# A change to a kernel

A Trainium2 kernel in raw Bass. Each change is traced through the code before it is run; then its result is given, and at the end why.

## The inputs

From the reference program:

~~~python
kernel_name = 'mk_cond_resid_d2_seqx_r8_3fe478'
~~~

The reference program's inputs, by name, type and shape:

~~~text
x: float32 [8, 128, 128]
itok_B_0_8: int32 [8]
itok_B_0_2: int32 [8]
L0_cond_W1: float32 [10, 128, 32]
L0_cond_b1: float32 [10, 32]
L0_cond_W2: float32 [10, 32, 128]
L0_cond_b2: float32 [10, 128]
L0_cond_gamma: float32 [10, 128]
L0_cond_beta: float32 [10, 128]
L1_cond_expert_wi: float32 [4, 128, 512]
L1_cond_expert_wo: float32 [4, 512, 128]
L1_cond_share_wi: float32 [3, 128, 512]
L1_cond_share_wo: float32 [3, 512, 128]
L1_cond_gate_vecs: float32 [3, 4]
L1_cond_gate_w1: float32 [512, 128]
L1_cond_gate_w2: float32 [128, 4]
~~~

## The kernel

This version passes the check below. Parts that the changes do not touch are left out, as marked.

~~~python
from contextlib import ExitStack
import concourse.bass as bass
from concourse import mybir
def conditional_residual_mlps(
    nc: bass.Bass,
    x: bass.AP,
    language: bass.AP,
    kind: bass.AP,
    W1: bass.AP,
    b1: bass.AP,
    W2: bass.AP,
    b2: bass.AP,
    gamma: bass.AP,
    beta: bass.AP,
    expert_wi: bass.AP,
    expert_wo: bass.AP,
    share_wi: bass.AP,
    share_wo: bass.AP,
    gate_vecs: bass.AP,
    gate_w1: bass.AP,
    gate_w2: bass.AP,
    out: bass.AP,
):
# ... lines 24 to 26 left out
    ALU = mybir.AluOpType
    ACT = mybir.ActivationFunctionType
    AX = mybir.AxisListType
    B, S, D = x.shape
    L, _, A = W1.shape
    E, _, F = expert_wi.shape
    SH = share_wi.shape[0]
    T = gate_vecs.shape[0]
    G = SH + 1
    P = 128
    HB = P // A
    NH = B // HB
    HT = HB * S
    FC = F // P
    M = SH + E
    EPS = 1e-5
    assert S == P and D == P and HT == 512 and E == T + 1 and NH == 2 and FC == 4
    ALL, PARTS = None, (0, 1)
    SIZES = (2, 3, 4)
    SLOT_OF = [(par, i) for par in range(2) for i in range(len(SIZES))]
    SLOTS = len(SLOT_OF)
    RUNS = ([("shared", 0, m, ALL) for m in range(SH - 1)]
# ... lines 49 to 51 left out
    SETS, RING = SH + SLOTS, 4
    BUFS = SH + RING
    NQ, NK = 2 * len(SIZES), B + 1
    STEPS = {0: {3: 3, 4: 3, 5: -3, 6: 3}, 1: {0: 1, 2: 1, 3: -2, 4: 4, 5: 1, 6: -2, 7: 1}, 2: {0: 4, 4: -4},
             3: {1: -2, 3: 2, 5: -2, 6: 2, 8: -2}, 4: {3: -2, 4: 2, 6: -2}, 5: {4: -2}}
    UNITS = [(r, c) for r in range(len(RUNS)) for c in range(FC)]
    FIRST_SLOT, END_SLOT = SH - 1, SH - 1 + SLOTS
    LAST = len(RUNS) - 1
    GATE_RUN = LAST - SH
    WARM = 8
    NBUF = 3
    AHEAD = NBUF - 1
    PAIR = 2
    PAIRS = B // PAIR
    GATES = [END_SLOT * FC + 6, (GATE_RUN + 1) * FC + 1]
    BY_POOL = (0, 1)
    MIXTURE_AT = [[(4 + i, i % G, 2 + i // G) for i in range(2 * G)],
                  [(4, 0, HB), (5, 0, HB + 1), (6, 1, HB), (7, 1, HB + 1), (9, 2, HB), (10, 2, HB + 1)]]
    E_AT = {(FIRST_SLOT + 3) * FC + 2 + b: [b] for b in range(B)}
    O_AT = {END_SLOT * FC + 2: [0, 1], END_SLOT * FC + 3: [2, 3], END_SLOT * FC + 4: [4]}
    O_AT.update({END_SLOT * FC + b: [b] for b in range(HB + 1, B)})
    SET_ORDER = [0, 1] + list(range(SH, SETS)) + [2]
    HIGH_AT = {2: [(3, 0)], 3: [(3, 1)], 6: [(4, 0)], 7: [(4, 1)], 9: [(5, 0)], 10: [(5, 1)]}
    for n, w in enumerate(SET_ORDER[5:]):
        HIGH_AT.update({(n + 3) * FC: [(w, 0)], (n + 3) * FC + 2: [(w, 1)]})
    RESULTS = {10: 0, 12: 1}
    ctx = ExitStack()
    with ctx:
        def sb(name, shape, dt=f32):
            return ctx.enter_context(nc.sbuf_tensor(name, shape, dt))
        def sem(name):
            return ctx.enter_context(nc.semaphore(name))
        x_in = sb("x_in", [P, B, D])
        lang_p = sb("lang_p", [P, B], i32)
        kind_p = sb("kind_p", [P, B], i32)
        W1s = sb("W1s", [P, B, A])
        W2z = sb("W2z", [P, NH, HB, D])
        b1_l = sb("b1_l", [L, A])
        par_l = sb("par_l", [L, 3, D])
        gv = sb("gv", [P, T, E])
        gw1 = sb("gw1", [P, G, D])
        gw2 = sb("gw2", [P, G])
        w_raw = sb("w_raw", [P, 2, BUFS, F])
        ident = sb("ident", [P, P])
        ones = sb("ones", [P, P])
        lang_no = sb("lang_no", [L, 1])
        one = sb("one", [1, 2])
        lang_f = sb("lang_f", [L, B])
        onehot = sb("onehot", [L, B])
        b1_c = sb("b1_c", [P, NH])
        cols_c = sb("cols_c", [P, 2, B])
        warm = sb("warm", [P, HT], mybir.dt.bfloat16)
        xT = sb("xT", [P, B * S])
        ha = sb("ha", [P, NH, S])
        xT_beta = sb("xT_beta", [P, B * S])
        z = sb("z", [P, B, D])
# ... lines 108 to 132 left out
        N_TAB = B + 2 * NQ
# ... lines 134 to 138 left out
        es = sb("es", [P, 2, B, S])
        gprod = sb("gprod", [P, NH, HB, G])
        gmax = sb("gmax", [P, NH, HB])
        ge = sb("ge", [P, NH, HB, G])
        gsum = sb("gsum", [P, NH, HB])
        grec = sb("grec", [P, NH, HB])
        g = sb("g", [P, NH, HB, G])
        prod = sb("prod", [P, G, S])
        prod2 = sb("prod2", [P, G // 2, S])
        prod1 = sb("prod1", [P, PAIR, S])
        comb = sb("comb", [P, B, S])
        o_sb = sb("o_sb", [P, B, D])
        bank = [ctx.enter_context(nc.psum_tensor(f"bank{n}", [P, 512], f32)) for n in range(8)]
        h_ps = bank[0:NBUF]
        b1_ps = bank[1]
        cols_ps = bank[0]
        acc = bank[3:5]
        xt_ps = [bank[5], bank[3]]
        w1_ps = bank[6]
        y_ps = [bank[7], bank[4], bank[5], bank[7]]
        zt_ps = [bank[1:3], [bank[6], bank[5]]]
        gh_ps = bank[6]
        gl_ps = gh_ps[:, P:]
        last_acc = bank[7]
        t_ps = [bank[5], bank[5], bank[0], bank[1]]
        s_lang, s_kind, s_b1in, s_par, s_gv, s_gate = (
            sem(n) for n in ("s_lang", "s_kind", "s_b1in", "s_par", "s_gv", "s_gate"))
        s_x = [sem(f"s_x_half{h}") for h in range(NH)]
        s_w1 = [sem(f"s_w1_half{h}") for h in range(NH)]
        s_w2 = [sem(f"s_w2_half{h}") for h in range(NH)]
        s_wi = [sem(f"s_wi{w}") for w in range(SETS)]
        s_wo = [sem(f"s_wo{w}") for w in range(SETS)]
        s_ident = sem("s_ident")
        s_gb = sem("s_gb")
        s_ones = sem("s_ones")
        s_langno = sem("s_langno")
        s_zero = sem("s_zero")
        s_onehot = sem("s_onehot")
        s_warm = sem("s_warm")
        s_one = sem("s_one")
        s_cols = sem("s_cols")
        s_colsc = sem("s_colsc")
        s_b1c = sem("s_b1c")
        s_b1p = sem("s_b1p")
        s_xt = sem("s_xt")
        s_xtc = [sem(f"s_xtc_half{h}") for h in range(NH)]
        s_ve = sem("s_ve")
        s_h0 = sem("s_h0")
        s_h0a = sem("s_h0a")
        s_y = sem("s_y")
        s_xb = sem("s_xb")
        s_stat = sem("s_stat")
# ... lines 191 to 227 left out
        def half(h):
            return slice(h * HB, (h + 1) * HB)
        def cols(h):
            return slice(h * HT, (h + 1) * HT)
        def seq(b):
            return slice(b * S, (b + 1) * S)
        def pair(n):
            return slice(n * PAIR * S, (n + 1) * PAIR * S)
        def on_all(row):
            return row.rearrange("(a b) -> a b", a=1).to_broadcast([P, B])
        def set_of(r):
            return RUNS[r][2] if RUNS[r][0] == "shared" else r - FIRST_SLOT + SH
        def buf(w):
            return w if w < SH else SH + (w - SH) % RING
        def place(k, what):
            return B + SLOTS * what + k
        def size(k):
            return SIZES[SLOT_OF[k][1]]
        def tokens(row, part):
            if part is ALL:
                return row
            n = S // len(PARTS)
            return row.rearrange("p (s t) -> p s t", t=S)[:, :, part * n:(part + 1) * n]
        def packed(row, r):
            run = RUNS[r]
            if run[0] == "shared":
                return row if run[3] is ALL else row[:, 0:HT // len(PARTS)].rearrange("p (s t) -> p s t", s=HB)
            return row[:, 0:size(run[1]) * S].rearrange("p (s t) -> p s t", t=S)
        def acc_of(r):
            if RUNS[r][0] != "shared":
                return packed(acc[r % 2][:, :], r)
            _, h, m, part = RUNS[r]
            return tokens((last_acc if part is not ALL and m == SH - 1 else acc[r % 2])[:, :], part)
        results = list(RESULTS.values()) + list(range(len(RESULTS), PAIRS))
        block = ctx.enter_context(nc.Block())
        def loaded(engine, name, row, tops):
            regs = [engine.alloc_register(f"{name}{n}") for n in range(len(tops))]
            engine.reg_load(regs, row)
            return [engine.snap(reg, min_val=0, max_val=top) for reg, top in zip(regs, tops)]
        def load_starts(engine):
            engine.wait_ge(s_tab, 1)
            return loaded(engine, "start", tab_i[0:1, place(0, 0):place(SLOTS, 0)], [B - size(k) for k in range(SLOTS)])
        def load_adapters(engine, h, js):
            first, last = h * HB + js[0], h * HB + js[-1]
            langs = loaded(engine, f"lang{first}_", lang_p[0:1, first:last + 1], [L - 1] * len(js))
            for j, lang in zip(js, langs):
                engine.dma_start(W1s[:, h * HB + j, :],
                                 W1[bass.ds(lang, 1), :, :].rearrange("l d a -> (l d) a")).then_inc(s_w1[h], 16)
            engine.wait_ge(s_zero, 1)
            for j, lang in zip(js, langs):
                engine.dma_start(W2z[A * j:A * j + A, h, j, :],
                                 W2[bass.ds(lang, 1), :, :].rearrange("l a d -> (l a) d")).then_inc(s_w2[h], 16)
        def load_wi(engine, w, src):
            if w >= SH + RING:
                engine.wait_ge(s_wl[w - RING], 2)
            engine.dma_start(w_raw[:, 0, buf(w), :], src).then_inc(s_wi[w], 16)
        def load_wo(engine, w, src):
            engine.dma_start(w_raw[:, 1, buf(w), :].rearrange("p (c d) -> p c d", d=D),
                             src.rearrange("(c p) d -> p c d", p=P)).then_inc(s_wo[w], 16)
        @block.sync
        def _(sp):
            sp.dma_start(lang_p[:, :], on_all(language)).then_inc(s_lang, 16)
            sp.dma_start(x_in[:, half(0), :], x[half(0), :, :].rearrange("b s d -> s b d")).then_inc(s_x[0], 16)
            sp.dma_start(kind_p[:, :], on_all(kind)).then_inc(s_kind, 16)
            sp.dma_start(x_in[:, half(1), :], x[half(1), :, :].rearrange("b s d -> s b d")).then_inc(s_x[1], 16)
            def load_slot(k):
                e = experts[k]
                load_wi(sp, SH + k, expert_wi[bass.ds(e, 1), :, :].rearrange("e d f -> (e d) f"))
                load_wo(sp, SH + k, expert_wo[bass.ds(e, 1), :, :].rearrange("e f d -> (e f) d"))
            sp.wait_ge(s_lang, 16)
            load_adapters(sp, 0, (0, 1))
            load_adapters(sp, 1, range(HB))
            load_wi(sp, 1, share_wi[1, :, :])
            load_wo(sp, 1, share_wo[1, :, :])
            sp.wait_ge(s_tab, 1)
            experts = loaded(sp, "expert", tab_i[0:1, place(0, 1):place(SLOTS, 1)], [E - 1] * SLOTS)
            for k in range(RING):
                load_slot(k)
            ranks = loaded(sp, "rank", tab_i[0:1, 0:B], [B - 1] * B)
            def placed(b):
                return xs[:, :, :, :].bitcast(f32)[:, bass.ds(ranks[b], 1), :, :]
            def given(b):
                return x1hl[:, b:b + 1, :, :].bitcast(f32)
            sp.wait_ge(s_x1h, PAIRS // 2)
            sp.wait_ge(s_x1l, PAIRS // 2)
            for b in range(HB):
                sp.dma_start(placed(b), given(b)).then_inc(s_xs, 16)
            for w in range(SH - 1, SH):
                load_wi(sp, w, share_wi[w, :, :])
                load_wo(sp, w, share_wo[w, :, :])
            sp.dma_start(gw1[:, :, :], gate_w1.rearrange("(i p) d -> p i d", p=P)).then_inc(s_gate, 16)
            sp.dma_start(gw2[:, :], gate_w2).then_inc(s_gate, 16)
            for k in range(RING, SLOTS):
                load_slot(k)
            sp.wait_ge(s_x1h, PAIRS)
            sp.wait_ge(s_x1l, PAIRS)
            for b in range(HB, B):
                sp.dma_start(given(b), placed(b)).then_inc(s_back, 16)
            for i, n in enumerate(results):
                b = slice(n * PAIR, (n + 1) * PAIR)
                sp.wait_ge(s_o, i + 1)
                sp.dma_start(out[b, :, :].rearrange("b s d -> s b d"), o_sb[:, b, :]).then_inc(s_store, 16)
            sp.wait_ge(s_store, 16 * PAIRS)
        @block.gpsimd
        def _(pool):
            chain = [0]
            def link(ins):
                chain[0] += 1
                ins.then_inc(s_pool, 1)
                pool.wait_ge(s_pool, chain[0])
            nc.gpsimd.iota(lang_no[:, :], pattern=[[0, 1]], base=0, channel_multiplier=1,
                           allow_small_or_imprecise_dtypes=True).then_inc(s_langno, 1)
            nc.gpsimd.iota(seq_no[:, :], pattern=[[1, NK]], base=0, channel_multiplier=0,
                           allow_small_or_imprecise_dtypes=True).then_inc(s_seqno, 1)
            link(nc.gpsimd.memset(ident[:, :], 0.0))
            nc.gpsimd.affine_select(out=ident[:, :], in_=ident[:, :], compare_op=ALU.not_equal, fill=1.0,
                                    base=0, pattern=[[-1, P]], channel_multiplier=1).then_inc(s_ident, 1)
            pool.dma_start(par_l[:, 0, :], b2).then_inc(s_par, 16)
# ... lines 346 to 354 left out
            for par in range(2):
                nc.gpsimd.memset(steps[:, par, len(SIZES):, 0:1], 2.0 + par).then_inc(s_steps, 1)
            def inverse_deviation(n):
                pool.wait_ge(s_ve, n + 1)
                b = slice(n * PAIR, (n + 1) * PAIR)
                nc.gpsimd.tensor_tensor(rstd[:, b], ve[:, b], minus_half[:, :], ALU.pow).then_inc(s_rstd, 1)
            def weights_low(w, ks=(0, 1)):
                for k in ks:
                    pool.wait_ge(s_wh[w], k + 1)
                    nc.gpsimd.tensor_tensor(wl[:, k, w, :], w_raw[:, k, buf(w), :],
                                            wh[:, k, w, :].bitcast(f32), ALU.subtract).then_inc(s_wl[w], 1)
            def sequence_weights():
                pool.wait_ge(s_tab, 1)
                pool.wait_ge(s_gvq, 2)
                link(nc.gpsimd.tensor_tensor(gq[:, :, :], gq[:, :, :], gm[:, :].unsqueeze(2).to_broadcast([P, T, E]),
                                             ALU.mult))
                for par, ts, e in ((0, slice(0, 1), 0), (0, slice(1, 3), 2), (1, slice(0, 2), 1), (1, slice(2, 3), 3)):
                    n = ts.stop - ts.start
                    link(nc.gpsimd.tensor_tensor(picked[:, par, ts, :], of_type[:, ts, :],
                                                 gq[:, ts, e:e + 1].to_broadcast([P, n, B]), ALU.mult))
                link(nc.gpsimd.tensor_tensor(w_seq[:, :, :], picked[:, :, 0, :], picked[:, :, 1, :], ALU.add))
                nc.gpsimd.tensor_tensor(w_seq[:, :, :], w_seq[:, :, :], picked[:, :, 2, :], ALU.add).then_inc(s_wseq, 1)
# ... lines 377 to 389 left out
            for b in BY_POOL:
                link(nc.gpsimd.tensor_tensor(prod[:, :, :], mix[:, :, seq(b)],
                                             g[:, 0, b, :].unsqueeze(2).to_broadcast([P, G, S]), ALU.mult))
                link(nc.gpsimd.tensor_tensor(prod2[:, :, :], prod[:, 0:2, :], prod[:, 2:4, :], ALU.add))
                link(nc.gpsimd.tensor_tensor(prod1[:, 0, :], prod2[:, 0, :], prod2[:, 1, :], ALU.add))
                nc.gpsimd.tensor_tensor(comb[:, b, :], prod1[:, 0, :], x1T[:, seq(b)], ALU.add).then_inc(s_part, 1)
            pool.wait_ge(s_g, 2)
            n, b, j = PAIRS - 1, slice(B - PAIR, B), slice(HB - PAIR, HB)
            pool.wait_ge(s_out, LAST - 1)
            link(nc.gpsimd.tensor_tensor(prod[:, :, :].rearrange("p (i b) s -> p i b s", i=2),
                                         mix[:, 0:2, pair(n)].rearrange("p i (b s) -> p i b s", s=S),
                                         g[:, 1, j, 0:2].rearrange("p b i -> p i b").unsqueeze(3)
                                         .to_broadcast([P, 2, PAIR, S]), ALU.mult))
            link(nc.gpsimd.tensor_tensor(prod2[:, :, :], prod[:, 0:2, :], prod[:, 2:4, :], ALU.add))
            link(nc.gpsimd.tensor_tensor(prod1[:, :, :], prod2[:, :, :],
                                         x1T[:, pair(n)].rearrange("p (b s) -> p b s", s=S), ALU.add))
            pool.wait_ge(s_out, LAST)
            link(nc.gpsimd.tensor_tensor(prod[:, 0:2, :], mix[:, 2, pair(n)].rearrange("p (b s) -> p b s", s=S),
                                         g[:, 1, j, 2:3].to_broadcast([P, PAIR, S]), ALU.mult))
            nc.gpsimd.tensor_tensor(comb[:, b, :], prod1[:, :, :], prod[:, 0:2, :], ALU.add).then_inc(s_part, 1)
        @block.scalar
        def _(act):
            act.wait_ge(s_one, 1)
            nc.scalar.activation(one[:, 1:2], one[:, 0:1], ACT.Exp)
            act.dma_start(b1_l[:, :], b1).then_inc(s_b1in, 16)
            act.wait_ge(s_lang, 16)
            load_adapters(act, 0, (2, 3))
            load_wi(act, 0, share_wi[0, :, :])
            load_wo(act, 0, share_wo[0, :, :])
            def add_beta(h, js=range(HB)):
                act.wait_ge(s_colsc, 1)
                if h == 0:
                    act.wait_ge(s_xtc[0], 1)
                for b in (h * HB + j for j in js):
                    nc.scalar.activation(xT_beta[:, seq(b)], xT[:, seq(b)], ACT.Identity,
                                         bias=cols_c[:, 1, b:b + 1]).then_inc(s_xb, 1)
            def adapter_relu(h):
                act.wait_ge(s_h0, h + 1)
                act.wait_ge(s_b1c, 1)
                nc.scalar.activation(ha[:, h, :], w1_ps[:, seq(h)], ACT.Relu, bias=b1_c[:, h:h + 1]).then_inc(s_h0a, 1)
            def x1_high(n):
                act.wait_ge(s_x1, n + 1)
                if n >= PAIRS // 2:
                    for b in range(n * PAIR, (n + 1) * PAIR):
                        ins = nc.scalar.activation(xs[:, bass.ds(ranks[b], 1), 0, :],
                                                   x1T[:, seq(b)].rearrange("p (a s) -> p a s", a=1), ACT.Copy)
                    ins.then_inc(s_x1h, 1)
                    return
                nc.scalar.activation(x1hl[:, n * PAIR:(n + 1) * PAIR, 0, :],
                                     x1T[:, pair(n)].rearrange("p (b s) -> p b s", s=S), ACT.Copy).then_inc(s_x1h, 1)
            def weights_high(w, k):
                act.wait_ge((s_wi, s_wo)[k][w], 16)
                nc.scalar.activation(wh[:, k, w, :], w_raw[:, k, buf(w), :], ACT.Copy).then_inc(s_wh[w], 1)
            def hidden_high(u):
                act.wait_ge(s_mm1, u + 1)
                if u >= NBUF:
                    act.wait_ge(s_mm2, u - NBUF + 1)
                r = UNITS[u][0]
                nc.scalar.activation(packed(hh[:, u % NBUF, :], r), packed(h_ps[u % NBUF][:, :], r),
                                     ACT.Relu).then_inc(s_hh, 1)
            def shared_output(r):
                _, h, m, part = RUNS[r]
                act.wait_ge(s_mm2, (r + 1) * FC)
                dst, src = tokens(mix[:, 1 + m, cols(h)], part), acc_of(r)
                if r == GATE_RUN:
                    dst, src = dst[:, :, 0], src[:, :, 0]
                nc.scalar.activation(dst, src, ACT.Copy).then_inc(s_out, 1)
            def slot_output(r):
                act.wait_ge(s_mm2, (r + 1) * FC)
                k = RUNS[r][1]
                if SLOT_OF[k][1]:
                    act.wait_ge(s_out, r)
                nc.scalar.activation(es[:, SLOT_OF[k][0], bass.ds(starts[k], size(k)), :], acc_of(r),
                                     ACT.Copy).then_inc(s_out, 1)
            def gate_exp(h):
                act.wait_ge(s_gd, h + 1)
                nc.scalar.activation(ge[:, h, :, :], ge[:, h, :, :], ACT.Exp).then_inc(s_ge, 1)
            def result(n):
                act.wait_ge(s_ot, results.index(n) + 1)
                nc.scalar.activation(o_sb[:, n * PAIR:(n + 1) * PAIR, :].rearrange("p b d -> p (b d)"),
                                     t_ps[n][:, 0:PAIR * S], ACT.Copy).then_inc(s_o, 1)
            def gate_vec_exp():
                act.wait_ge(s_gvq, 1)
                nc.scalar.activation(gq[:, :, :], gq[:, :, :], ACT.Exp).then_inc(s_gve, 1)
            adapter_relu(0)
            act.wait_ge(s_tab, 1)
            table = loaded(act, "table", tab_i[0:1, HB:place(SLOTS, 0)],
                           [B - 1] * HB + [B - size(k) for k in range(SLOTS)])
            ranks, starts = dict(zip(range(HB, B), table)), table[HB:]
            act.wait_ge(s_xt, 2)
            nc.scalar.activation(xT[:, cols(1)], xt_ps[1][:, :], ACT.Copy).then_inc(s_xtc[1], 1)
            weights_high(0, 0)
            add_beta(0)
            adapter_relu(1)
            x1_high(0)
            x1_high(1)
            weights_high(0, 1)
            act.wait_ge(s_xtc[1], 1)
            add_beta(1)
            for u, (r, c) in enumerate(UNITS):
                hidden_high(u)
                if u < 2:
                    weights_high(1, u)
# ... lines 493 to 498 left out
                if r and c == (2 if r <= FIRST_SLOT else 1):
                    if RUNS[r - 1][0] == "shared":
                        shared_output(r - 1)
                    else:
                        slot_output(r - 1)
                for h in range(NH):
                    if u == GATES[h] + 3:
                        gate_exp(h)
# ... lines 507 to 510 left out
        def _(dve):
            chain = [0]
            def link(ins):
                chain[0] += 1
                ins.then_inc(s_dve, 1)
                dve.wait_ge(s_dve, chain[0])
            nc.vector.memset(warm[:, :], 0.0).then_inc(s_warm, 1)
            nc.vector.memset(one[:, 0:1], 1.0).then_inc(s_one, 1)
            nc.vector.memset(W2z[:, :, :, :], 0.0).then_inc(s_zero, 1)
            nc.vector.memset(ones[:, :], 1.0).then_inc(s_ones, 1)
            dve.wait_ge(s_lang, 16)
            link(nc.vector.tensor_copy(lang_f[:, :], lang_p[0:L, :]))
            dve.wait_ge(s_langno, 1)
            nc.vector.tensor_scalar(onehot[:, :], lang_f[:, :], lang_no[:, :], None, ALU.is_equal).then_inc(s_onehot, 1)
            def tt(dst, a, b, op):
                link(nc.vector.tensor_tensor(dst, a, b, op))
            def stt(dst, a, scalar, b, op0, op1):
                link(nc.vector.scalar_tensor_tensor(out=dst, in0=a, scalar=scalar, in1=b, op0=op0, op1=op1))
            def total(dst, src):
                link(nc.vector.tensor_reduce(dst, src, AX.X, ALU.add))
            def one_seq(row):
                return row.rearrange("p (a s) -> p a s", a=1)
            def across(v, n):
                return v.unsqueeze(1).to_broadcast([P, n, v.shape[1]])
            def down(v, n):
                return v.unsqueeze(2).to_broadcast([P, v.shape[1], n])
            def sort_by_type():
                dve.wait_ge(s_kind, 16)
                dve.wait_ge(s_seqno, 1)
                no_b = seq_no[:, 0:B]
                link(nc.vector.tensor_copy(kind_f[:, :], kind_p[:, :]))
                tt(below[:, :, :], across(kind_f[:, :], 2), down(seq_no[:, 1:3], B), ALU.is_lt)
                total(split[:, :], below[:, :, :])
                tt(of_type[:, :, :], across(kind_f[:, :], T), down(seq_no[:, 0:T], B), ALU.is_equal)
                tt(reached[:, :, :], down(split[:, :], NK), across(seq_no[:, :], 2), ALU.is_ge)
                stt(key[:, :], kind_f[:, :], float(B), no_b, ALU.mult, ALU.add)
                tt(sq[:, :, :], across(key[:, :], B), down(key[:, :], B), ALU.is_lt)
                total(tab[:, 0:B], sq[:, :, :])
            def window_tables():
                dve.wait_ge(s_steps, sum(len(at) for at in STEPS.values()) + 2)
                tt(taken[:, :, :, :], steps[:, :, :, :], reached[:, :, :].unsqueeze(2).to_broadcast([P, 2, NQ, NK]),
                   ALU.mult)
                total(tab[:, B:].rearrange("p (w s i) -> p s w i", w=2, s=2),
                      taken[:, :, :, :].rearrange("p s (w i) k -> p s w i k", w=2))
                nc.vector.tensor_copy(tab_i[:, :], tab[:, :]).then_inc(s_tab, 1)
            def gate_vec_shift():
                dve.wait_ge(s_gv, 16)
                link(nc.vector.tensor_scalar(gv[:, :, :], gv[:, :, :], 10.0, None, ALU.mult))
                link(nc.vector.tensor_reduce(gm[:, :], gv[:, :, :], AX.X, ALU.max))
                nc.vector.tensor_tensor(gq[:, :, :], gv[:, :, :], gm[:, :].unsqueeze(2).to_broadcast([P, T, E]),
                                        ALU.subtract).then_inc(s_gvq, 1)
            def gate_vec_sum():
                dve.wait_ge(s_gve, 1)
                link(nc.vector.tensor_reduce(gs[:, :], gq[:, :, :], AX.X, ALU.add))
                nc.vector.reciprocal(gm[:, :], gs[:, :]).then_inc(s_gvq, 1)
            def load_ranks(lo, hi):
                dve.wait_ge(s_tab, 1)
                return dict(zip(range(lo, hi), loaded(dve, f"rank{lo}_", tab_i[0:1, lo:hi], [B - 1] * (hi - lo))))
            def norm_stats(n):
                dve.wait_ge(s_y, n + 1)
                for b in range(n * PAIR, (n + 1) * PAIR):
                    nc.vector.bn_stats(stats[:, b, :], y_ps[n][:, seq(b % PAIR)]).then_inc(s_stat, 1)
                for b in range(n * PAIR, (n + 1) * PAIR):
                    dve.wait_ge(s_stat, b + 1)
                    nc.vector.bn_aggr(mv[:, b, :], stats[:, b, :]).then_inc(s_mv, 1)
                dve.wait_ge(s_mv, PAIR * (n + 1))
                b = slice(n * PAIR, (n + 1) * PAIR)
                nc.vector.tensor_scalar(ve[:, b], mv[:, b, 1], EPS, None, ALU.add).then_inc(s_ve, 1)
            def norm_apply(n):
                dve.wait_ge(s_rstd, n + 1)
                for b in range(n * PAIR, (n + 1) * PAIR):
                    dve.wait_ge(s_mv, b + 1)
                    nc.vector.tensor_scalar(z[:, b, :], y_ps[n][:, seq(b % PAIR)], mv[:, b, 0:1], rstd[:, b:b + 1],
                                            ALU.subtract, ALU.mult).then_inc(s_z, 1)
            def x1_transposed(n):
                h, k = divmod(n, 2)
                dve.wait_ge(s_zt, n + 1)
                dve.wait_ge(s_xb, PAIR * (n + 1))
                for i in range(PAIR):
                    b = n * PAIR + i
                    ins = nc.vector.scalar_tensor_tensor(out=x1T[:, seq(b)], in0=zt_ps[h][k][:, seq(i)],
                                                         scalar=cols_c[:, 0, b:b + 1], in1=xT_beta[:, seq(b)],
                                                         op0=ALU.mult, op1=ALU.add)
                ins.then_inc(s_x1, 1)
            def x1_low(n):
                dve.wait_ge(s_x1h, n + 1)
                if n >= PAIRS // 2:
                    for b in range(n * PAIR, (n + 1) * PAIR):
                        place_b = bass.ds(ranks[b], 1)
                        ins = nc.vector.tensor_tensor(xs[:, place_b, 1, :], one_seq(x1T[:, seq(b)]),
                                                      xs[:, place_b, 0, :].bitcast(f32), ALU.subtract)
                    ins.then_inc(s_x1l, 1)
                    return
                b = slice(n * PAIR, (n + 1) * PAIR)
                nc.vector.tensor_tensor(x1hl[:, b, 1, :], x1T[:, pair(n)].rearrange("p (b s) -> p b s", s=S),
                                        x1hl[:, b, 0, :].bitcast(f32), ALU.subtract).then_inc(s_x1l, 1)
            def weights_low(m, k):
                dve.wait_ge(s_wh[m], k + 1)
                nc.vector.tensor_tensor(wl[:, k, m, :], w_raw[:, k, m, :], wh[:, k, m, :].bitcast(f32),
                                        ALU.subtract).then_inc(s_wl[m], 1)
            def hidden_low(u):
                dve.wait_ge(s_hh, u + 1)
                r = UNITS[u][0]
                nc.vector.scalar_tensor_tensor(out=packed(hl[:, u % NBUF, :], r),
                                               in0=packed(h_ps[u % NBUF][:, :], r), scalar=0.0,
                                               in1=packed(hh[:, u % NBUF, :].bitcast(f32), r), op0=ALU.max,
                                               op1=ALU.subtract).then_inc(s_hl, 1)
            def even_part(b):
                dve.wait_ge(s_out, FIRST_SLOT + len(SIZES))
                dve.wait_ge(s_wseq, 1)
                nc.vector.tensor_scalar(one_seq(mix[:, 0, seq(b)]), es[:, 0, bass.ds(ranks[b], 1), :],
                                        w_seq[:, 0, b:b + 1], None, ALU.mult).then_inc(s_ec_even, 1)
            def odd_part(b):
                dve.wait_ge(s_out, END_SLOT)
                dve.wait_ge(s_ec_even, b + 1)
                nc.vector.scalar_tensor_tensor(out=one_seq(mix[:, 0, seq(b)]), in0=es[:, 1, bass.ds(ranks[b], 1), :],
                                               scalar=w_seq[:, 1, b:b + 1], in1=one_seq(mix[:, 0, seq(b)]),
                                               op0=ALU.mult, op1=ALU.add).then_inc(s_ec, 1)
            def gate_products(h):
                dve.wait_ge(s_ga, h + 1)
                nc.vector.scalar_tensor_tensor(out=gprod[:, h, :, :],
                                               in0=gh_ps[:, 0:HB].unsqueeze(2).to_broadcast([P, HB, G]), scalar=0.0,
                                               in1=gw2[:, :].unsqueeze(1).to_broadcast([P, HB, G]), op0=ALU.max,
                                               op1=ALU.mult).then_inc(s_gp, 1)
            def gate_shift(h):
                dve.wait_ge(s_gl, h + 1)
                logits = gl_ps[:, 0:HB * G].rearrange("p (b g) -> p b g", g=G)
                link(nc.vector.tensor_reduce(gmax[:, h, :], logits, AX.X, ALU.max))
                nc.vector.tensor_tensor(ge[:, h, :, :], logits, gmax[:, h, :].unsqueeze(2).to_broadcast([P, HB, G]),
                                        ALU.subtract).then_inc(s_gd, 1)
            def gate_weights(h):
                dve.wait_ge(s_ge, h + 1)
                link(nc.vector.tensor_reduce(gsum[:, h, :], ge[:, h, :, :], AX.X, ALU.add))
                link(nc.vector.reciprocal(grec[:, h, :], gsum[:, h, :]))
                nc.vector.tensor_tensor(g[:, h, :, :], ge[:, h, :, :], grec[:, h, :].unsqueeze(2).to_broadcast([P, HB, G]),
                                        ALU.mult).then_inc(s_g, 1)
                dve.wait_ge(s_g, h + 1)
            done = {}
            def mixture_term(i, b):
                if b in done:
                    dve.wait_ge(s_dve, done[b])
                if i == 0:
                    dve.wait_ge(s_ec, b + 1)
                h, j = divmod(b, HB)
                ins = nc.vector.scalar_tensor_tensor(
                    out=comb[:, b, :], in0=mix[:, i, seq(b)] if h == 0 or i < G - 1 else last_acc[:, seq(j)],
                    scalar=g[:, h, j, i:i + 1], in1=comb[:, b, :] if i else x1T[:, seq(b)],
                    op0=ALU.mult, op1=ALU.add)
                if i == G - 1:
                    ins.then_inc(s_comb, 1)
                else:
                    chain[0] += 1
                    ins.then_inc(s_dve, 1)
                    done[b] = chain[0]
            dve.wait_ge(s_xt, 1)
            nc.vector.tensor_copy(xT[:, cols(0)], xt_ps[0][:, :]).then_inc(s_xtc[0], 1)
            dve.wait_ge(s_b1p, 1)
            nc.vector.tensor_copy(b1_c[:, :], b1_ps[:, 0:NH]).then_inc(s_b1c, 1)
            sort_by_type()
            window_tables()
            norm_stats(0)
            norm_stats(1)
            dve.wait_ge(s_cols, 1)
            nc.vector.tensor_copy(cols_c[:, :, :].rearrange("p n b -> p (n b)"), cols_ps[:, 0:2 * B]).then_inc(s_colsc, 1)
            norm_apply(0)
            norm_apply(1)
            dve.wait_ge(s_colsc, 1)
            x1_transposed(0)
            x1_transposed(1)
            x1_low(0)
            x1_low(1)
            norm_stats(2)
            norm_stats(3)
            for u, (r, c) in enumerate(UNITS):
                hidden_low(u)
# ... lines 686 to 704 left out
                for b in O_AT.get(u, ()):
                    odd_part(b)
                for h in range(NH):
                    if u == GATES[h] + 2:
                        gate_products(h)
# ... lines 710 to 712 left out
                    for at, i, b in MIXTURE_AT[h]:
                        if u == GATES[h] + at:
                            if h and i and b == HB:
                                dve.wait_ge(s_out, LAST - 2 + i)
                            mixture_term(i, b)
            dve.wait_ge(s_mm2, len(UNITS))
            for b in range(HB, B):
                if b == B - PAIR:
                    dve.wait_ge(s_part, len(BY_POOL) + 1)
                mixture_term(G - 1, b)
            dve.wait_ge(s_ot, PAIRS)
            dve.wait_ge(s_o, PAIRS - 1)
            nc.vector.tensor_copy(o_sb[:, B - PAIR:B, :].rearrange("p b d -> p (b d)"),
                                  t_ps[PAIRS - 1][:, 0:PAIR * S]).then_inc(s_o, 1)
        @block.tensor
        def _(pe):
            def transpose_x(h):
                pe.wait_ge(s_x[h], 16)
                for j in range(HB):
                    mm = nc.tensor.transpose(xt_ps[h][:, seq(j)], x_in[:, h * HB + j, :], ident[:, :])
                mm.then_inc(s_xt, 1)
            def adapter_in(h):
                pe.wait_ge(s_xtc[h], 1)
                pe.wait_ge(s_w1[h], 16 * HB)
                if h:
                    pe.wait_ge(s_h0a, h)
                for j in range(HB):
                    mm = nc.tensor.matmul(w1_ps[A * j:A * j + A, seq(h)], W1s[:, h * HB + j, :], xT[:, seq(h * HB + j)],
                                          start=True, stop=True, skip_group_check=True)
                mm.then_inc(s_h0, 1)
            def adapter_bias():
                for j in range(HB):
                    mm = nc.tensor.matmul(b1_ps[A * j:A * j + A, 0:NH], b1_l[:, :], onehot[:, j:B:HB],
                                          start=True, stop=True, skip_group_check=True)
                mm.then_inc(s_b1p, 1)
            def residual(n):
                if n == 2:
                    pe.wait_ge(s_xtc[0], 1)
                if n == 3:
                    pe.wait_ge(s_z, PAIR)
                nc.tensor.matmul(y_ps[n][:, pair(0)], ident[:, :], x_in[:, n * PAIR:(n + 1) * PAIR, :], start=True,
                                 stop=False, skip_group_check=True)
            def residual_bias(n):
                for i in range(PAIR):
                    b = n * PAIR + i
                    nc.tensor.matmul(y_ps[n][:, seq(i)], onehot[:, b:b + 1].to_broadcast([L, P]), par_l[:, 0, :],
                                     start=False, stop=False, skip_group_check=True)
            def adapter_out(h):
                pe.wait_ge(s_w2[h], 16 * HB)
                pe.wait_ge(s_h0a, h + 1)
                for k in range(2):
                    nc.tensor.matmul(y_ps[2 * h + k][:, pair(0)], ha[:, h, :], W2z[:, h, k * PAIR:(k + 1) * PAIR, :],
                                     start=False, stop=True, skip_group_check=True).then_inc(s_y, 1)
            def transpose_z(n):
                h, k = divmod(n, 2)
                pe.wait_ge(s_z, PAIR * (n + 1))
                if n == 2:
                    pe.wait_ge(s_h0a, 2)
                for i in range(PAIR):
                    mm = nc.tensor.transpose(zt_ps[h][k][:, seq(i)], z[:, n * PAIR + i, :], ident[:, :])
                mm.then_inc(s_zt, 1)
            def first_product(u):
                r, c = UNITS[u]
                run, w = RUNS[r], set_of(r)
                if c == 0 and r <= END_SLOT:
                    pe.wait_ge(s_wh[w], 1)
                    pe.wait_ge(s_wl[w], 1)
                if u == 0:
                    pe.wait_ge(s_x1h, PAIRS // 2)
                if run == ("slot", 0) and c == 0:
                    pe.wait_ge(s_xs, 16 * HB)
                    pe.wait_ge(s_x1h, PAIRS)
                    pe.wait_ge(s_x1l, PAIRS)
                if run == ("shared", 1, 0, PARTS[0]) and c == 0:
                    pe.wait_ge(s_back, 16 * HB)
                if u >= NBUF:
                    pe.wait_ge(s_hl, u - NBUF + 1)
                dst, chunk = packed(h_ps[u % NBUF][:, :], r), slice(c * P, (c + 1) * P)
                if run[0] == "slot":
                    high, low = (xs[:, bass.ds(starts[run[1]], size(run[1])), i, :] for i in range(2))
                else:
                    n = S // len(PARTS)
                    part = slice(0, S) if run[3] is ALL else slice(run[3] * n, (run[3] + 1) * n)
                    high, low = (x1hl[:, half(run[1]), i, part] for i in range(2))
                nc.tensor.matmul(dst, wh[:, 0, w, chunk], high, start=True, stop=False)
                nc.tensor.matmul(dst, wl[:, 0, w, chunk], high, start=False, stop=False)
                if u == 0:
                    pe.wait_ge(s_x1l, PAIRS // 2)
                nc.tensor.matmul(dst, wh[:, 0, w, chunk], low, start=False, stop=True).then_inc(s_mm1, 1)
            def second_product(u):
                r, c = UNITS[u]
# ... lines 804 to 809 left out
                if c == 0 and r >= 2:
                    pe.wait_ge(s_out, r - 1)
                nc.tensor.matmul(dst, wh[:, 1, w, chunk], hi, start=(c == 0), stop=False)
                nc.tensor.matmul(dst, wl[:, 1, w, chunk], hi, start=False, stop=False)
                pe.wait_ge(s_hl, u + 1)
                nc.tensor.matmul(dst, wh[:, 1, w, chunk], lo, start=False, stop=(c == FC - 1)).then_inc(s_mm2, 1)
            def gate_hidden(h):
                for i in range(G):
                    mm = nc.tensor.matmul(gh_ps[:, 0:HB], gw1[:, i, :], mix[:, i, cols(h)][:, 0:HT:S],
                                          start=(i == 0), stop=(i == G - 1))
                mm.then_inc(s_ga, 1)
            def gate_logits(h):
                pe.wait_ge(s_gp, h + 1)
                nc.tensor.matmul(gl_ps[:, 0:HB * G], ones[:, :], gprod[:, h, :, :].rearrange("p b g -> p (b g)"),
                                 start=True, stop=True).then_inc(s_gl, 1)
            def transpose_result(n):
                if n < PAIRS // 2 and results.index(n):
                    pe.wait_ge(s_o, results.index(n))
                for i in range(PAIR):
                    b, dst = n * PAIR + i, t_ps[n][:, seq(i)]
                    if b in BY_POOL:
                        pe.wait_ge(s_part, BY_POOL.index(b) + 1)
                    else:
                        pe.wait_ge(s_comb, b + 1 - len(BY_POOL))
                    mm = nc.tensor.transpose(dst, comb[:, b, :], ident[:, :])
                mm.then_inc(s_ot, 1)
            def raise_clock():
                for _ in range(WARM):
                    nc.tensor.matmul(acc[1][:, :], warm[:, 0:P], warm[:, :], start=True, stop=True)
            pe.wait_ge(s_warm, 1)
            raise_clock()
            pe.wait_ge(s_ident, 1)
            transpose_x(0)
            pe.wait_ge(s_onehot, 1)
            pe.wait_ge(s_b1in, 16)
            adapter_bias()
            residual(0)
            residual(1)
            pe.wait_ge(s_par, 16)
            residual_bias(0)
            adapter_in(0)
            residual_bias(1)
            adapter_out(0)
            transpose_x(1)
            pe.wait_ge(s_gb, 32)
            for n in (1, 2):
                mm = nc.tensor.matmul(cols_ps[:, (n - 1) * B:n * B], par_l[:, n, :], onehot[:, :],
                                      start=True, stop=True)
            mm.then_inc(s_cols, 1)
            residual(2)
            residual_bias(2)
            adapter_in(1)
            starts = load_starts(pe)
            transpose_z(0)
            residual(3)
            transpose_z(1)
            residual_bias(3)
            adapter_out(1)
            for u in range(AHEAD):
                first_product(u)
            for u, (r, c) in enumerate(UNITS):
                if u + AHEAD < len(UNITS):
                    first_product(u + AHEAD)
                for h in range(NH):
                    if u == GATES[h] + 1:
                        gate_logits(h)
                second_product(u)
                if u in (1, 2):
                    transpose_z(u + 1)
                for h in range(NH):
                    if u == GATES[h]:
                        pe.wait_ge(s_out, (END_SLOT + 1, GATE_RUN + 1)[h])
# ... lines 882 to 886 left out
                if u - GATES[0] in RESULTS:
                    transpose_result(RESULTS[u - GATES[0]])
            for n in range(PAIRS // 2, PAIRS):
                transpose_result(n)
_INS = ['x', 'itok_B_0_8', 'itok_B_0_2', 'L0_cond_W1', 'L0_cond_b1', 'L0_cond_W2', 'L0_cond_b2', 'L0_cond_gamma',
        'L0_cond_beta', 'L1_cond_expert_wi', 'L1_cond_expert_wo', 'L1_cond_share_wi', 'L1_cond_share_wo',
        'L1_cond_gate_vecs', 'L1_cond_gate_w1', 'L1_cond_gate_w2']
def kernel(**inputs):
# ... lines 895 to 897 left out
    from concourse.bass_utils import run_bass_kernel_spmd as _run
    nc = _bacc.Bacc("TRN2", target_bir_lowering=False, num_devices=1)
    arrays, args = {}, []
    for name in _INS:
        a = _np.ascontiguousarray(inputs[name])
        arrays[f"in_{name}_dram"] = a
        args.append(nc.dram_tensor(f"in_{name}_dram", a.shape, _mybir.dt.from_np(a.dtype), kind="ExternalInput").ap())
    shape = inputs['x'].shape
    args.append(nc.dram_tensor("out_0_dram", shape, _mybir.dt.from_np(_np.dtype('float32')),
# ... lines 907 to 911 left out
~~~

## The check

Each version is built for the chip and then run in the instruction-level simulator with its race detector on. The run must end, and the outputs must be finite and agree with the reference within bounds. A version can fail by a data race, a semaphore race, a deadlock, NaN or inf, wrong values, a read of memory that it has not written, or a refusal by the build. The simulator fills memory that was never written with NaN and refuses most reads of bytes that still belong to an earlier tile.

## Change 1, to the kernel above

~~~diff
--- before.py
+++ after.py
@@ -84,6 +84,7 @@
         x_in = sb("x_in", [P, B, D])
         lang_p = sb("lang_p", [P, B], i32)
         kind_p = sb("kind_p", [P, B], i32)
+        W1t = sb("W1t", [P, L, A])
         W1s = sb("W1s", [P, B, A])
         W2z = sb("W2z", [P, NH, HB, D])
         b1_l = sb("b1_l", [L, A])
@@ -164,8 +165,9 @@
         s_lang, s_kind, s_b1in, s_par, s_gv, s_gate = (
             sem(n) for n in ("s_lang", "s_kind", "s_b1in", "s_par", "s_gv", "s_gate"))
         s_x = [sem(f"s_x_half{h}") for h in range(NH)]
-        s_w1 = [sem(f"s_w1_half{h}") for h in range(NH)]
-        s_w2 = [sem(f"s_w2_half{h}") for h in range(NH)]
+        s_w1 = sem("s_w1")
+        s_w1c = [sem(f"s_w1c_half{h}") for h in range(NH)]
+        s_w2 = [sem(f"s_w2_pair{n}") for n in range(PAIRS)]
         s_wi = [sem(f"s_wi{w}") for w in range(SETS)]
         s_wo = [sem(f"s_wo{w}") for w in range(SETS)]
         s_ident = sem("s_ident")
@@ -267,16 +269,11 @@
         def load_starts(engine):
             engine.wait_ge(s_tab, 1)
             return loaded(engine, "start", tab_i[0:1, place(0, 0):place(SLOTS, 0)], [B - size(k) for k in range(SLOTS)])
-        def load_adapters(engine, h, js):
-            first, last = h * HB + js[0], h * HB + js[-1]
-            langs = loaded(engine, f"lang{first}_", lang_p[0:1, first:last + 1], [L - 1] * len(js))
-            for j, lang in zip(js, langs):
-                engine.dma_start(W1s[:, h * HB + j, :],
-                                 W1[bass.ds(lang, 1), :, :].rearrange("l d a -> (l d) a")).then_inc(s_w1[h], 16)
+        def load_adapters(engine, langs, h):
             engine.wait_ge(s_zero, 1)
-            for j, lang in zip(js, langs):
-                engine.dma_start(W2z[A * j:A * j + A, h, j, :],
-                                 W2[bass.ds(lang, 1), :, :].rearrange("l a d -> (l a) d")).then_inc(s_w2[h], 16)
+            for j in range(HB):
+                engine.dma_start(W2z[A * j:A * j + A, h, j, :], W2[bass.ds(langs[h * HB + j], 1), :, :]
+                                 .rearrange("l a d -> (l a) d")).then_inc(s_w2[(h * HB + j) // PAIR], 16)
         def load_wi(engine, w, src):
             if w >= SH + RING:
                 engine.wait_ge(s_wl[w - RING], 2)
@@ -288,6 +285,7 @@
         def _(sp):
             sp.dma_start(lang_p[:, :], on_all(language)).then_inc(s_lang, 16)
             sp.dma_start(x_in[:, half(0), :], x[half(0), :, :].rearrange("b s d -> s b d")).then_inc(s_x[0], 16)
+            sp.dma_start(W1t[:, :, :], W1.rearrange("l d a -> d l a")).then_inc(s_w1, 16)
             sp.dma_start(kind_p[:, :], on_all(kind)).then_inc(s_kind, 16)
             sp.dma_start(x_in[:, half(1), :], x[half(1), :, :].rearrange("b s d -> s b d")).then_inc(s_x[1], 16)
             def load_slot(k):
@@ -295,8 +293,11 @@
                 load_wi(sp, SH + k, expert_wi[bass.ds(e, 1), :, :].rearrange("e d f -> (e d) f"))
                 load_wo(sp, SH + k, expert_wo[bass.ds(e, 1), :, :].rearrange("e f d -> (e f) d"))
             sp.wait_ge(s_lang, 16)
-            load_adapters(sp, 0, (0, 1))
-            load_adapters(sp, 1, range(HB))
+            langs = loaded(sp, "lang", lang_p[0:1, :], [L - 1] * B)
+            load_adapters(sp, langs, 0)
+            load_wi(sp, 0, share_wi[0, :, :])
+            load_wo(sp, 0, share_wo[0, :, :])
+            load_adapters(sp, langs, 1)
             load_wi(sp, 1, share_wi[1, :, :])
             load_wo(sp, 1, share_wo[1, :, :])
             sp.wait_ge(s_tab, 1)
@@ -413,13 +414,16 @@
             nc.scalar.activation(one[:, 1:2], one[:, 0:1], ACT.Exp)
             act.dma_start(b1_l[:, :], b1).then_inc(s_b1in, 16)
             act.wait_ge(s_lang, 16)
-            load_adapters(act, 0, (2, 3))
-            load_wi(act, 0, share_wi[0, :, :])
-            load_wo(act, 0, share_wo[0, :, :])
+            langs = loaded(act, "lang", lang_p[0:1, :], [L - 1] * B)
+            def pick_adapters(h):
+                act.wait_ge(s_w1, 16)
+                for b in range(h * HB, (h + 1) * HB):
+                    nc.scalar.activation(W1s[:, b:b + 1, :], W1t[:, bass.ds(langs[b], 1), :],
+                                         ACT.Copy).then_inc(s_w1c[h], 1)
             def add_beta(h, js=range(HB)):
                 act.wait_ge(s_colsc, 1)
                 if h == 0:
-                    act.wait_ge(s_xtc[0], 1)
+                    act.wait_ge(s_xtc[0], 2)
                 for b in (h * HB + j for j in js):
                     nc.scalar.activation(xT_beta[:, seq(b)], xT[:, seq(b)], ACT.Identity,
                                          bias=cols_c[:, 1, b:b + 1]).then_inc(s_xb, 1)
@@ -471,7 +475,11 @@
             def gate_vec_exp():
                 act.wait_ge(s_gvq, 1)
                 nc.scalar.activation(gq[:, :, :], gq[:, :, :], ACT.Exp).then_inc(s_gve, 1)
+            pick_adapters(0)
+            act.wait_ge(s_xt, 1)
+            nc.scalar.activation(xT[:, pair(1)], xt_ps[0][:, pair(1)], ACT.Copy).then_inc(s_xtc[0], 1)
             adapter_relu(0)
+            pick_adapters(1)
             act.wait_ge(s_tab, 1)
             table = loaded(act, "table", tab_i[0:1, HB:place(SLOTS, 0)],
                            [B - 1] * HB + [B - size(k) for k in range(SLOTS)])
@@ -663,12 +671,12 @@
                     ins.then_inc(s_dve, 1)
                     done[b] = chain[0]
             dve.wait_ge(s_xt, 1)
-            nc.vector.tensor_copy(xT[:, cols(0)], xt_ps[0][:, :]).then_inc(s_xtc[0], 1)
+            nc.vector.tensor_copy(xT[:, pair(0)], xt_ps[0][:, pair(0)]).then_inc(s_xtc[0], 1)
             dve.wait_ge(s_b1p, 1)
             nc.vector.tensor_copy(b1_c[:, :], b1_ps[:, 0:NH]).then_inc(s_b1c, 1)
             sort_by_type()
+            norm_stats(0)
             window_tables()
-            norm_stats(0)
             norm_stats(1)
             dve.wait_ge(s_cols, 1)
             nc.vector.tensor_copy(cols_c[:, :, :].rearrange("p n b -> p (n b)"), cols_ps[:, 0:2 * B]).then_inc(s_colsc, 1)
@@ -732,8 +740,8 @@
                     mm = nc.tensor.transpose(xt_ps[h][:, seq(j)], x_in[:, h * HB + j, :], ident[:, :])
                 mm.then_inc(s_xt, 1)
             def adapter_in(h):
-                pe.wait_ge(s_xtc[h], 1)
-                pe.wait_ge(s_w1[h], 16 * HB)
+                pe.wait_ge(s_xtc[h], (2, 1)[h])
+                pe.wait_ge(s_w1c[h], HB)
                 if h:
                     pe.wait_ge(s_h0a, h)
                 for j in range(HB):
@@ -747,7 +755,7 @@
                 mm.then_inc(s_b1p, 1)
             def residual(n):
                 if n == 2:
-                    pe.wait_ge(s_xtc[0], 1)
+                    pe.wait_ge(s_xtc[0], 2)
                 if n == 3:
                     pe.wait_ge(s_z, PAIR)
                 nc.tensor.matmul(y_ps[n][:, pair(0)], ident[:, :], x_in[:, n * PAIR:(n + 1) * PAIR, :], start=True,
@@ -757,12 +765,12 @@
                     b = n * PAIR + i
                     nc.tensor.matmul(y_ps[n][:, seq(i)], onehot[:, b:b + 1].to_broadcast([L, P]), par_l[:, 0, :],
                                      start=False, stop=False, skip_group_check=True)
-            def adapter_out(h):
-                pe.wait_ge(s_w2[h], 16 * HB)
+            def adapter_out(n):
+                h, k = divmod(n, 2)
+                pe.wait_ge(s_w2[n], 16 * PAIR)
                 pe.wait_ge(s_h0a, h + 1)
-                for k in range(2):
-                    nc.tensor.matmul(y_ps[2 * h + k][:, pair(0)], ha[:, h, :], W2z[:, h, k * PAIR:(k + 1) * PAIR, :],
-                                     start=False, stop=True, skip_group_check=True).then_inc(s_y, 1)
+                nc.tensor.matmul(y_ps[n][:, pair(0)], ha[:, h, :], W2z[:, h, k * PAIR:(k + 1) * PAIR, :],
+                                 start=False, stop=True, skip_group_check=True).then_inc(s_y, 1)
             def transpose_z(n):
                 h, k = divmod(n, 2)
                 pe.wait_ge(s_z, PAIR * (n + 1))
@@ -844,12 +852,13 @@
             pe.wait_ge(s_b1in, 16)
             adapter_bias()
             residual(0)
-            residual(1)
+            adapter_in(0)
             pe.wait_ge(s_par, 16)
             residual_bias(0)
-            adapter_in(0)
+            adapter_out(0)
+            residual(1)
             residual_bias(1)
-            adapter_out(0)
+            adapter_out(1)
             transpose_x(1)
             pe.wait_ge(s_gb, 32)
             for n in (1, 2):
@@ -863,8 +872,9 @@
             transpose_z(0)
             residual(3)
             transpose_z(1)
+            adapter_out(2)
             residual_bias(3)
-            adapter_out(1)
+            adapter_out(3)
             for u in range(AHEAD):
                 first_product(u)
             for u, (r, c) in enumerate(UNITS):
~~~

### Trace

1. The hunks, in order.
 - Adds SBUF `W1t` [P, L, A].
 - `s_w1` becomes one semaphore, `s_w1c` is one per half, and `s_w2` is one per pair.
 - `load_adapters` keeps only the W2z loads.
 - SP adds the `W1t` DMA, loads all B language registers, loads both W2 halves and takes over shared set 0.
 - ACT loads B language registers and gains `pick_adapters`. `add_beta` waits for `s_xtc[0]` at 2.
 - ACT picks half 0, copies `xT[:, pair(1)]` from `xt_ps[0]` (bank5), and picks half 1 after `adapter_relu(0)`.
 - DVE copies only `pair(0)` of bank5. `norm_stats(0)` moves before `window_tables`.
 - PE changes the waits in `adapter_in` and `residual(2)`, splits `adapter_out` by pair, and reorders calls.

2. `W1t` and `W1s`. `W1t[:, :, :]` receives `W1.rearrange("l d a -> d l a")`, of shape [128, L, 32], with contiguous runs of 32 fp32. Its one DMA raises `s_w1` by 16. `pick_adapters` waits for 16, the full count that the Trainium skill requires in "DMA: Bandwidth & Descriptors". It then reads [P, 1, A] and writes [P, 1, A] in SBUF, which is legal on ACT. For h=0, b=0..3 raises `s_w1c[0]` to 4; for h=1, b=4..7 raises `s_w1c[1]` to 4. PE waits for `HB` = 4 in each. Every byte of `W1s` is written before its read.

3. `W2z`. The DVE memset precedes the loads through `s_zero`. Pair n gets two DMAs: for n=0, b=0 and 1; for n=3, b=6 and 7. That makes 32 on `s_w2[n]`, and `adapter_out` waits for 32. For n=1 the slice is `W2z[:, 0, 2:4, :]`. Row blocks j=0..3 of those columns hold either memset zeros or the loads of j=2,3, which `s_w2[1]` covers. For n=0 the loads of j=2,3 touch other columns. No overlap remains.

4. Registers and space. SP uses 8 language, 6 expert and 8 rank registers (22, against 20 before). ACT uses 8 plus 10 (18, against 12). Both engines now use names `lang0..7`. Names already carry an index where one engine loads twice, and nothing printed asks for uniqueness between engines. `W1t` adds L*128 bytes, a small growth.

5. Does the shared weight set 0 keep its writers? SP alone now calls `load_wi(sp, 0, ...)` and `load_wo(sp, 0, ...)`, and each semaphore gets 16. The ACT calls are removed, so there is no double increment.

6. Can the new DVE order deadlock? `norm_stats(0)` needs `s_y` at 1, from `adapter_out(0)`. That needs `s_w2[0]` (SP, before its `s_tab` wait), `s_par` (Pool) and `s_h0a` at 1. `adapter_relu(0)` needs `s_h0` and `s_b1c`. The `b1_c` copy stands before `sort_by_type`, and `adapter_in(0)` needs `s_xtc[0]` at 2 and `s_w1c[0]` at 4, which come from work before any `s_tab` wait. `window_tables` follows. ACT reaches its `s_tab` wait only after `pick_adapters(1)`, which needs nothing but `s_w1`. The chain ends, with no cycle.

7. Is PE accumulation still in order? Bank7: residual(0), bias(0), out(0). Bank4: residual(1), bias(1), out(1). Bank5: residual(2), bias(2), out(2). Bank7 again: residual(3) after `s_z` at 2, bias(3), out(3). Each group opens with `start=True` and no other start falls between in its bank. The `s_y` increments arrive as 1, 2, 3, 4, and matmuls complete in program order per the TensorE page. While DVE reads bank7 in `norm_stats(0)`, PE writes bank4, bank3 or bank0. After `adapter_out(2)` DVE may read bank5, while PE writes bank7 and then the `h_ps` banks and bank3. These orders hold.

8. Who touches bank5 around the split copy? PE writes it in `transpose_x(0)`, whose last transpose raises `s_xt` to 1. DVE then executes:
 `dve.wait_ge(s_xt, 1)` and `tensor_copy(xT[:, pair(0)], xt_ps[0][:, pair(0)])`.
 ACT executes:
 `act.wait_ge(s_xt, 1)` and `activation(xT[:, pair(1)], xt_ps[0][:, pair(1)], ACT.Copy)`.
 The xT destinations are columns 0..255 and 256..511, so they are disjoint. PE's next write, `residual(2)`, waits for `s_xtc[0]` at 2, so both readers are finished by then.

9. Are the two readers ordered with each other? `s_xtc[0]` is raised by both and neither waits for the other before its copy. ACT's earlier waits are `s_one`, `s_lang`, `s_w1` and `s_xt`. DVE raises `s_one` before its copy begins, and no other of these comes from DVE. DVE waits for nothing from ACT before its copy. So an ACT read and a DVE read of bank5, on all four quadrants (128 partitions), have no order. The two column ranges share one 2 KiB bank (0..1023 and 1024..2047 bytes). The Trainium skill, "PSUM — Partial Sum Buffer", states that a ScalarE read with a VectorE read on one bank and quadrant raises `PSUM_COLLISION`, disjoint columns included. The former code had a single DVE reader here.

10. Does timing keep them apart? ACT must first do four picks after the `W1t` DMA, and DVE may finish earlier. That is duration only, with no semaphore. If `W1t` lands before x half 0 is transposed, both engines are released by the same `s_xt` increment.

11. Are the shared semaphores sound? The waits on `s_xtc[0]` in `add_beta`, `adapter_in` and `residual` all ask for 2, the full total, so either arrival order satisfies them equally. `s_xtc[1]` keeps one ACT increment.

12. The left-out lines in kernel and second_product are not altered by the diff. Data counts, accumulation and waits all close. The open fault is the unordered pair of reads in bank5, a PSUM bank conflict. It produces no stale data by dependency alone, so it counts only if the detector includes reads against reads. The forecast is that the race detector reports this conflict between ACT and DVE, with a pass as the main alternative.

Verdict before the run: it fails with a data race (chance of passing: 42 in 100).

### Result

The version failed with a data race.

~~~text
PsumBankConflict: PSUM bank conflict (core 0): Activation READ(bank5) and the earlier DVE READ(bank5) both use PSUM bank 5, partitions 0-31, and nothing orders them: the earlier instruction is DVE instruction #7 and engine Activation is only synchronized with DVE instructions through #2.
Prior Instruction I-858 : DVE TensorCopy wait:S[s_xt]>=1 out=[dt.float32@xT_set:[[1024, 128], [1, 256]]] in=[dt.float32@bank5_set:[[512, 128], [1, 256]]]  update:S[s_xtc_half0]++1
[cut]
~~~

## Trying a fix

Step 9 found it: bank5 is read by DVE instruction #7, the `pair(0)` copy, and by Activation's `pair(1)` copy. Activation knows DVE only through #2, the `s_one` memset. The message is cut. Separate banks supply safety and keep both copies concurrent; `bank[2]` is idle then.

~~~diff
--- before.py
+++ after.py
@@ -156,4 +156,5 @@
         acc = bank[3:5]
         xt_ps = [bank[5], bank[3]]
+        xt_high = bank[2]
         w1_ps = bank[6]
         y_ps = [bank[7], bank[4], bank[5], bank[7]]
@@ -478,5 +479,5 @@
             pick_adapters(0)
             act.wait_ge(s_xt, 1)
-            nc.scalar.activation(xT[:, pair(1)], xt_ps[0][:, pair(1)], ACT.Copy).then_inc(s_xtc[0], 1)
+            nc.scalar.activation(xT[:, pair(1)], xt_high[:, pair(1)], ACT.Copy).then_inc(s_xtc[0], 1)
             adapter_relu(0)
             pick_adapters(1)
@@ -738,5 +739,6 @@
                 pe.wait_ge(s_x[h], 16)
                 for j in range(HB):
-                    mm = nc.tensor.transpose(xt_ps[h][:, seq(j)], x_in[:, h * HB + j, :], ident[:, :])
+                    dst = xt_high if h == 0 and j >= PAIR else xt_ps[h]
+                    mm = nc.tensor.transpose(dst[:, seq(j)], x_in[:, h * HB + j, :], ident[:, :])
                 mm.then_inc(s_xt, 1)
             def adapter_in(h):
~~~

The two copies now read bank5 and bank2, and `s_xt` still follows all four transposes. The next printed PE write to bank2 is `transpose_z(1)`, behind `adapter_in(0)`, whose wait for `s_xtc[0]` at 2 covers the ACT read. No semaphore count or PSUM total changes. The remaining risk is a hidden fault in the reordered PE and DVE calls or an unseen early user of bank2; the printed waits make a pass likely. Chance of passing: 87 in 100.

The patched version passed the check.

The pass confirms that separate banks cure the conflict; the patched version was not run on a chip. The patch adds no order between the two copies and keeps their possible overlap, giving up only bank2's idle time early in the kernel. The change's other hunks ran together, so none is proven alone. That bank2 has no other early user rests on the printed lines, as the forecast allowed. The printed lines show no second place to mend.

## Why change 1 failed

The deciding rule is in the message and in the Trainium skill's page "PSUM — Partial Sum Buffer": two engines on one bank and quadrant must be ordered, reads included. The kernel before the change was protected by having one DVE reader of the whole bank. By that page an overlap on trn2 raises `PSUM_COLLISION` and mostly returns wrong data to the readers, so a chip is exposed when the copies coincide (not run).

The trace in hindsight. The forecast before the run was right, and step 9 decided it with the reported pair.

Step 7 is false in "PE writes bank4, bank3 or bank0": during `norm_stats(0)` PE can also write bank5 by `residual(2)`. It cannot yet pass the wait in `adapter_in(1)` for `s_xtc[1]`, which ACT raises only after `s_tab`, and `window_tables` now follows `norm_stats(0)`. Bank5 is not bank7, so the step's conclusion survives.

Step 12 left open whether the check counts reads against reads, and the result settles that it does. Its condition holds for the check alone: by the PSUM page the hardware itself raises the error for a ScalarE read with a VectorE read, and the readers mostly get wrong data.

The patched version keeps the new DVE order and the pairwise `adapter_out`, and it passed with both.

To carry over. When one PSUM evacuation is split between ScalarE and VectorE, check that the two reads are in different banks, in different 32-partition quadrants of one bank, or ordered by a semaphore. Disjoint columns of one bank on the same quadrants, released by the same increment, are not enough.
